# A change to a kernel

A Trainium2 kernel in raw Bass. Each change is traced through the code before it is run; then its result is given, and at the end why.

## The inputs

From the reference program:

~~~python
kernel_name = 'mk_prb_d2_jaxref_r4_6f8ba7'
~~~

The reference program's inputs, by name, type and shape:

~~~text
L0_attn_x: float32 [8, 512, 256]
L0_attn_Wq: float32 [256, 1024]
L0_attn_Wk: float32 [256, 1024]
L0_attn_Wv: float32 [256, 512]
L0_attn_Wa: float32 [256, 8]
L0_attn_Wb: float32 [256, 8]
L0_attn_Wg: float32 [256, 512]
L0_attn_Wo: float32 [512, 256]
L0_attn_A_log: float32 [8]
L0_attn_dt_bias: float32 [8]
L0_attn_conv_q: float32 [1024, 4]
L0_attn_conv_k: float32 [1024, 4]
L0_attn_conv_v: float32 [512, 4]
L0_attn_o_norm_w: float32 [64]
L0_ffn_q_nw: float32 [255, 256]
L0_ffn_q_nb: float32 [255]
L0_ffn_q_w1: float32 [256, 256, 16]
L0_ffn_q_b1: float32 [256, 16]
L0_ffn_q_w2: float32 [256, 16, 256]
L0_ffn_q_b2: float32 [256, 256]
L0_ffn_k_nw: float32 [255, 256]
L0_ffn_k_nb: float32 [255]
L0_ffn_k_w1: float32 [256, 256, 16]
L0_ffn_k_b1: float32 [256, 16]
L0_ffn_k_w2: float32 [256, 16, 256]
L0_ffn_k_b2: float32 [256, 256]
L0_ffn_v_nw: float32 [255, 256]
L0_ffn_v_nb: float32 [255]
L0_ffn_v_w1: float32 [256, 256, 16]
L0_ffn_v_b1: float32 [256, 16]
L0_ffn_v_w2: float32 [256, 16, 256]
L0_ffn_v_b2: float32 [256, 256]
L0_ffn_f_nw: float32 [255, 256]
L0_ffn_f_nb: float32 [255]
L0_ffn_f_w1: float32 [256, 256, 16]
L0_ffn_f_b1: float32 [256, 16]
L0_ffn_f_w2: float32 [256, 16, 256]
L0_ffn_f_b2: float32 [256, 256]
L1_attn_Wq: float32 [256, 256]
L1_attn_Wk: float32 [256, 256]
L1_attn_Wv: float32 [256, 256]
L1_attn_Wo: float32 [256, 256]
L1_ffn_attn_norm_w: float32 [256]
L1_ffn_ffn_norm_w: float32 [256]
L1_ffn_wq: float32 [256, 256]
L1_ffn_wk: float32 [64, 256]
L1_ffn_wv: float32 [64, 256]
L1_ffn_wo: float32 [256, 256]
L1_ffn_gate_w: float32 [8, 256]
L1_ffn_expert_w: float32 [8, 256, 256]
~~~

## The kernel

This version passes the check below. Parts that the changes do not touch are left out, as marked.

~~~python
import numpy as np
import concourse.bass as bass
from concourse import mybir
from concourse.alu_op_type import AluOpType as ALU
from contextlib import ExitStack
F32 = mybir.dt.float32
BF16 = mybir.dt.bfloat16
I32 = mybir.dt.int32
U32 = mybir.dt.uint32
ACT = mybir.ActivationFunctionType
AX = mybir.AxisListType
ds = bass.ds
P = 128
# ... lines 14 to 20 left out
H = 4
# ... lines 22 to 24 left out
def side_by_side(main, *others):
    due = [0.0] * len(others)
    for _ in main:
        for j, (steps, rate) in enumerate(others):
            due[j] += rate
            while due[j] >= 1:
                next(steps, None)
                due[j] -= 1
# ... lines 33 to 40 left out
class Kernel:
    def __init__(self, nc, ctx, dram):
        self.nc, self.ctx, self.dram = nc, ctx, dram
        self.open = None
        self.psum = ctx.enter_context(nc.psum_tensor("banks", [P, 8, 512], F32))
        self.bank = [self.psum[:, b, :] for b in range(8)]
        self.over = self.sem("stage_over")
        self.weights = self.sem("weights_loaded")
# ... lines 49 to 52 left out
    def sem(self, name):
        return self.ctx.enter_context(self.nc.semaphore(name))
    def sems(self, name, n=2):
        return [self.sem(f"{name}_{k}") for k in range(n)]
    def keep(self, name, shape, dt=F32):
        return self.ctx.enter_context(self.nc.sbuf_tensor("c_" + name, shape, dt))
    def scoped(self):
        if self.open is not None:
            self.open.close()
        self.open = ExitStack()
        return self.beside()
    def beside(self):
        return lambda name, shape, dt=F32: self.open.enter_context(self.nc.sbuf_tensor("s_" + name, shape, dt))
    def stage(self):
# ... lines 67 to 92 stand in the diff
        e.wait_ge(self.g.weights, self.END)
        e.sem_inc(g.over, 1)
    def vector(self, e):
        g = self.g
        e.wait_ge(self.g.weights, self.END)
        for t, source in ((g.identb, g.ident), (g.onesb, g.ones), (g.upperb, g.upper), (g.negm, g.negm_f), (g.neglb, g.negl)):
            e.tensor_copy(t[:], source[:]).then_inc(self.rounded, 1)
# ... lines 100 to 110 left out
class Norms:
    V, T, S = 29, 5, 5
    def __init__(self, g):
        self.g = g
        self.n = g.stage()
        own = g.scoped()
        two = lambda name, shape: [own(f"{name}_{k}", shape) for k in range(2)]
# ... lines 118 to 152 left out
    def vector_side(self, e, k, i):
        g, bk = self.g, self.g.bank[4 * k:4 * k + 4]
# ... lines 155 to 167 left out
        if i:
            e.wait_ge(self.on_tensor[k], t0 - self.T + 2)
# ... lines 170 to 184 left out
        if i:
            e.wait_ge(self.on_tensor[k], t0 - self.T + 4)
# ... lines 187 to 209 left out
    def scalar_side(self, e, k, i):
        g, bk, rs = self.g, self.g.bank[4 * k:4 * k + 4], self.rs[k]
        me, v, t0, s = self.on_scalar[k], self.V * i, self.T * i, self.S * i
        e.wait_ge(self.on_vector[k], v + 8)
        e.activation(rs[:, :, 0:1], self.mv[k][:, :, 1:2], ACT.Sqrt, bias=g.eps5[:, 0:1]).then_inc(me, 1)
# ... lines 215 to 218 left out
        e.activation(rs[:, :, 2:3], rs[:, :, 2:3], ACT.Sqrt, bias=g.eps5[:, 0:1]).then_inc(me, 1)
# ... lines 220 to 235 left out
        g, bk = self.g, self.g.bank[4 * k:4 * k + 4]
# ... lines 237 to 255 left out
    def tensor(self, e):
# ... lines 257 to 262 left out
        for k in range(2):
            e.wait_ge(self.on_tensor[k], self.T * N_BATCH // 2)
# ... lines 265 to 268 left out
class Decays:
    def __init__(self, g):
        self.g = g
        self.n = g.stage()
        sb = g.scoped()
# ... lines 274 to 277 left out
        self.ab_in, self.kinds_out = g.sem("decays_ab_loaded"), g.sem("decays_kinds_stored")
        self.logits, self.on_scalar, self.sums, self.made = (g.sem("decays_" + n) for n in ("logits", "scalar", "sums", "kinds_made"))
# ... lines 280 to 290 left out
        g, z, m, az, sp, gg, out, N, bk = self.g, self.z, self.m, self.az, self.sp, self.gg, self.out, self.N, self.g.bank
# ... lines 292 to 323 left out
    def scalar(self, e):
# ... lines 325 to 330 left out
        e.activation(az[:], az[:], ACT.Exp).then_inc(me, 1)
        e.wait_ge(me, 1)
        e.activation(sp[:], az[:], ACT.Ln, bias=g.one[:, 0:1]).then_inc(me, 1)
        e.activation(g.ea[:], g.alog[:], ACT.Exp).then_inc(me, 1)
        e.activation(m[:].rearrange("p (n h) -> p n h", h=HEADS), b_in, ACT.Sigmoid).then_inc(me, 1)
        e.wait_ge(self.logits, 9)
        for q in range(2):
            e.activation(out[:, q, 4], src(az, q), ACT.Exp).then_inc(me, 1)
            e.activation(out[:, q, 5], src(sp, q), ACT.Exp).then_inc(me, 1)
            e.activation(out[:, q, 6], src(self.z, q), ACT.Exp).then_inc(me, 1)
        e.wait_ge(me, 10)
        e.sem_inc(g.over, 1)
    def tensor(self, e):
        g, N, bk = self.g, self.N, self.g.bank
# ... lines 345 to 347 left out
        e.matmul(bk[1][:, 0:N], g.ones[:], self.gg[:], start=True, stop=True).then_inc(self.sums, 1)
# ... lines 349 to 353 left out
class Delta:
# ... lines 355 to 358 left out
    ITEMS = [("v", 0), ("v", 1)] + [(n, h) for h in range(H) for n in "kq"]
    STEPS, ITEM, GATE, VALUE, TURN = 50, 2, 22, 26, 30
    def __init__(self, g, routes):
        self.g = g
        self.n = g.stage()
        sb = g.scoped()
        self.routes = routes()
        self.w = sb("w_qkvg", [P, 2, KC, 1536])
        self.cw = sb("conv_w", [P, 2, 40])
        self.xT = sb("d_xT", [P, KC, SEQ])
        two = lambda n, shape: [sb(f"d_{n}{j}", shape) for j in range(2)]
        self.kd, self.sgw = two("kinds", [P, KINDS, TPB, H]), two("gate", [P, TPB, 256])
        self.kq = [sb(f"d_kq{j}", [P, H, 2, SEQ]) for j in range(3)]
        self.kdec, self.v = two("kdec", [P, TPB, H, P]), two("v", [P, TPB, H, 64])
# ... lines 373 to 382 stand in the diff
        sem = lambda n: g.sem("delta_" + n)
        self.xT_in, self.og_out = sem("xT_loaded"), sem("og_stored")
        self.kd_in = g.sems("delta_kinds_loaded")
        self.projected, self.gated, self.v_turned, self.k_turned, self.q_turned = (sem(n) for n in ("projected", "gated", "v_turned", "k_turned", "q_turned"))
# ... lines 387 to 395 stand in the diff
        return self.vT[:, h, :] if what == "v" else self.kq[n % 3][:, h, 0 if what == "k" else 1, :]
    def project_sync(self, e, n):
        D, par, b = self.g.dram, n % 2, n // 2
        for u in range(self.STEPS):
            if u == 0 and par == 0:
                if n:
                    e.wait_ge(self.gated, 2 * n)
                e.dma_start(self.xT[:], cols(D["xnT"], b)).then_inc(self.xT_in, 16)
            if u == self.GATE + 4:
                if n >= 2:
                    e.wait_ge(self.stepped, 28 * (n - 1))
                e.dma_start(self.kd[par][:].rearrange("p k t h -> p k (t h)"), D["kinds"][par, :, :, ds(b * TPB, TPB)].rearrange("p k t h -> p k (t h)")).then_inc(self.kd_in[par], 16)
# ... lines 408 to 411 left out
    def project_tensor(self, e, n):
        g, bk, par = self.g, self.g.bank, n % 2
        xT, w, vT, kq = self.xT, self.w, self.vT, self.kq[n % 3]
# ... lines 415 to 457 left out
    def project_scalar(self, e, n):
        g, bk, par, cw = self.g, self.g.bank, n % 2, self.cw
        for u in range(self.STEPS):
            j, i, q, r, t = self.at(u, self.ITEM + 1, 10), self.at(u, self.ITEM + 5, 9), self.at(u, self.GATE + 1, 2), self.at(u, self.VALUE + 1, 2), self.at(u, self.TURN + 1, 2 * TPB)
            if j is not None:
# ... lines 463 to 469 left out
                e.activation(self.dest(n, what, h), bk[6 + j % 2][:], ACT.Copy, scale=cw[:, par, k0 + 3:k0 + 4]).then_inc(self.tap0, 1)
# ... lines 471 to 475 left out
            if q is not None:
# ... lines 477 to 479 left out
                e.activation(self.sgw[par][:, 2 * q:2 * q + 2, :], bk[6][:].rearrange("p (t n) -> p t n", t=2), ACT.Silu).then_inc(self.gate_made, 1)
            if r is not None:
# ... lines 482 to 484 left out
                e.activation(self.v[par][:, 2 * r:2 * r + 2], bk[7 - r][:].rearrange("p (t h n) -> p t h n", t=2, h=H), ACT.Copy).then_inc(self.v_made, 1)
# ... lines 486 to 503 left out
    def project_vector(self, e, n):
        g, bk, par, cw = self.g, self.g.bank, n % 2, self.cw
        me, weights = self.scaled, self.kd[par][:, 2:4].rearrange("p k t h -> p k (t h)")
        for u in range(self.STEPS):
            j, t = self.at(u, self.ITEM + 2, 10), self.at(u, self.TURN + 2, 2 * TPB)
            if j is not None:
                what, h = self.ITEMS[j]
                k0, d = self.TAP[what] + 4 * h, self.dest(n, what, h)
                for a in (1, 2, 3):
# ... lines 513 to 516 left out
                    e.scalar_tensor_tensor(d[:, a:], bk[6 + j % 2][:, 0:SEQ - a], cw[:, par, k0 + 3 - a:k0 + 4 - a], d[:, a:], ALU.mult, ALU.add).then_inc(self.tap, 1)
            if t is not None and t % 2 == 0:
                t //= 2
                if t == 0:
                    e.wait_ge(self.kd_in[par], 16 * (n // 2 + 1))
                e.wait_ge(self.k_squared, 4 * n + t + 1)
                e.tensor_tensor(self.kdec[par][:, t], bk[7][:].rearrange("p (h n) -> p h n", h=H), self.kd[par][:, 5, t, :, None].broadcast_to((P, H, P)), ALU.mult).then_inc(self.kdec_made, 1)
            if u == self.TURN + 17:
# ... lines 525 to 528 left out
                e.tensor_scalar(self.eq[par][:], self.sums[:, 1], 1e-5, None, ALU.mult).then_inc(me, 1)
                e.wait_ge(me, 4 * n + 2)
                e.tensor_tensor(weights, weights, self.inv2[:, None, :].broadcast_to((P, 2, TPB * H)), ALU.mult).then_inc(me, 1)
            yield
    def project_gpsimd(self, e, n):
        g, par = self.g, n % 2
        gate, v = self.sgw[par][:].rearrange("p t (h v) -> p (t h) v", v=64), self.v[par][:].rearrange("p t h v -> p (t h) v")
        for u in range(self.STEPS):
            if u == self.GATE + 4:
                e.wait_ge(self.gate_made, 2 * n + 2)
                e.tensor_tensor(gate, gate, g.onw[:, None, :].broadcast_to((P, 16, 64)), ALU.mult).then_inc(self.gate_weighted, 1)
            if u == self.TURN + 19:
                e.wait_ge(self.v_made, 2 * n + 2)
# ... lines 542 to 552 stand in the diff
            ins = e.matmul(low[:, h * P:(h + 1) * P], kd[:, 0, t, h:h + 1].broadcast_to((P, P)), g.upper[:], start=False, stop=True, skip_group_check=True)
# ... lines 554 to 560 stand in the diff
        yield
        e.wait_ge(self.E_made, 4 * (2 * m + p) + 4)
        for h in (2, 3):
# ... lines 564 to 590 stand in the diff
                e.wait_ge(self.E_made, 4 * (2 * m + p) + h + 1)
                ins = e.scalar_tensor_tensor(M[:, h, :], b[:, c0:c0 + P], kd[:, 2, t, h:h + 1], E[:, h, :], ALU.mult, ALU.mult)
            if half:
                ins.then_inc(self.M_made, 1)
            elif n:
                e.wait_ge(self.O1, 4 * (n - 1) + t + 1)
# ... lines 597 to 711 stand in the diff
        kq, S = self.kq[n % 3], self.S
        for t in (2 * pair, 2 * pair + 1):
            s, m, p = 4 * n + t, 2 * n + pair, t % 2
            if t == 0:
                e.wait_ge(self.S_zero, n + 1)
            if s:
                e.wait_ge(self.stepped, 7 * s)
            e.wait_ge(self.silu, 10 * n + 10)
            for h in range(H):
                ins = e.matmul(bk[4][:, h * 64:h * 64 + 64], kq[:, h, 0, t * P:(t + 1) * P], S[:, h, :], start=True, stop=True)
            for h in range(H):
                ins = e.matmul(bk[4][:, 256 + h * 64:256 + h * 64 + 64], kq[:, h, 1, t * P:(t + 1) * P], S[:, h, :], start=True, stop=True)
            ins.then_inc(self.QS, 1)
# ... lines 725 to 733 stand in the diff
            e.wait_ge(self.stepped, 7 * s + 5)
            e.wait_ge(self.kdec_made, 4 * n + t + 1)
            for h in range(H):
                ins = e.matmul(bk[4][:, h * 64:h * 64 + 64], self.kdec[par][:, t, h, :], self.U[:, h, :], start=True, stop=True)
            for h in range(H):
                ins = e.matmul(bk[4][:, 256 + h * 64:256 + h * 64 + 64], self.Dm[t][:, h, :], self.U[:, h, :], start=True, stop=True)
            ins.then_inc(self.O1, 1)
            yield
            yield
        for _ in range(6 * pair):
            yield
    def state_vector(self, e, n, pair):
        bk, par = self.g.bank, n % 2
        kd, S, R, U, T1, o, o2, ss = self.kd[par], self.S, self.R, self.U, self.T1, self.o, self.o2, self.ss
# ... lines 748 to 750 left out
        for t in (2 * pair, 2 * pair + 1):
# ... lines 752 to 755 left out
            e.tensor_tensor(R[:], ps(4, 0), hb(4), ALU.mult).then_inc(me, 1)
            e.wait_ge(self.v_scaled, n + 1)
            e.wait_ge(me, 7 * s + 1)
            e.tensor_tensor(R[:], self.v[par][:, t], R[:], ALU.subtract).then_inc(me, 1)
# ... lines 760 to 765 left out
            e.wait_ge(self.Uh, s + 1)
# ... lines 767 to 774 left out
        if pair:
            yield
            e.wait_ge(self.o_squared, n + 1)
            e.tensor_reduce(ss[:], flat(o2), AX.X, ALU.add).then_inc(self.o_normed, 1)
            e.wait_ge(self.o_normed, 4 * n + 1)
            e.scalar_tensor_tensor(ss[:], ss[:], 1.0 / 64, self.eq[par][:], ALU.mult, ALU.add).then_inc(self.o_normed, 1)
# ... lines 781 to 785 left out
            e.tensor_tensor(flat(o2), flat(o), ss[:, :, None].broadcast_to((P, 16, 64)), ALU.mult).then_inc(self.o_normed, 1)
# ... lines 787 to 790 left out
        for _ in range(12):
# ... lines 792 to 799 left out
    def state_gpsimd(self, e, n, pair):
        flat = lambda t: t[:].rearrange("p t h v -> p (t h) v")
        par = n % 2
# ... lines 803 to 806 left out
        for _ in range(12):
            yield
        if pair:
# ... lines 810 to 817 left out
            e.tensor_tensor(flat(self.o2), flat(self.o2), self.sgw[par][:].rearrange("p t (h v) -> p (t h) v", v=64), ALU.mult).then_inc(self.o_gated, 1)
            yield
            yield
    def state_sync(self, e, n, pair):
        D, par = self.g.dram, n % 2
        for _ in range(12):
            yield
        if pair:
            for _ in range(5):
                yield
            e.wait_ge(self.o_gated, n + 1)
# ... lines 829 to 835 stand in the diff
        last = iter(())
        for n in range(self.CALLS):
# ... lines 838 to 848 stand in the diff
        finish(beside)
    def sync(self, e):
        g, D = self.g, self.g.dram
        e.wait_ge(g.over, 5 * self.n)
        e.dma_start(self.w[:].rearrange("p a c n -> p a (c n)"), D["w_qkvg"].rearrange("a p c n -> p a (c n)")).then_inc(g.weights, 16)
        e.dma_start(self.cw[:], D["conv_w"].rearrange("a p n -> p a n")).then_inc(g.weights, 16)
# ... lines 855 to 882 left out
class Routes:
    RT, V, SORT, PLACED = 8, 23, 44, 32
    ROUNDS = TILES // RT
    LEAD, RANKING, SEATING = 8, 28, 3 * (N_BATCH + 1)
    def __init__(self, g, trees, rows_in, cols_in, banks, before=None):
        self.g, self.trees, self.rows_in, self.cols_in = g, trees, rows_in, cols_in
        self.banks = [g.bank[b] for b in banks]
        own = g.beside()
        sb = lambda n, shape, dt=F32: own(f"r{trees[0]}_{n}", shape, dt)
# ... lines 892 to 900 left out
        if before is None:
            sem, sems = (lambda n: g.sem("routes_" + n)), (lambda n: g.sems("routes_" + n))
            self.tree_in, self.xT_in, self.logits, self.routed, self.counts, self.sorting, self.marked = (sem(n) for n in ("tree_loaded", "xT_loaded", "logits", "routed", "counts", "sorting", "marked"))
# ... lines 904 to 910 left out
    def steps_sync(self, e):
        D = self.g.dram
        for F in self.trees:
# ... lines 914 to 918 left out
            e.dma_start(self.nb[:], D["nb"][F][None, :].broadcast_to((P, LEAVES))).then_inc(self.tree_in, 16)
# ... lines 920 to 970 left out
    def leaves_vector(self, e, F, i):
# ... lines 972 to 976 left out
        for q in range(4):
            e.wait_ge(self.logits, 4 * r + q + 1)
            e.scalar_tensor_tensor(bit[:, 2 * q:2 * q + 2, :], self.banks[(4 * i + q) % len(self.banks)][:].rearrange("p (t n) -> p t n", t=2), -1.0, self.nb[:, None, :].broadcast_to((P, 2, LEAVES)), ALU.mult, ALU.is_lt).then_inc(me, 1)
# ... lines 980 to 1003 left out
        g, bank, me, s0 = self.g, self.banks[0], self.sorting, self.SORT * F
# ... lines 1005 to 1165 left out
class Segments:
    U, LAG = 9, 2
    COLUMNS_FROM = 6
    def __init__(self, g, trees, act, before=None):
        self.g, self.trees, self.act = g, trees, act
        self.n = g.stage()
        own, U = g.scoped(), self.U
        sb = lambda n, shape, dt=F32: own(f"q{trees[0]}_{n}", shape, dt)
# ... lines 1174 to 1179 left out
        if before is None:
            sem, sems = (lambda n: g.sem("segments_" + n)), (lambda n, k=2: g.sems("segments_" + n, k))
# ... lines 1182 to 1189 left out
        at = self.g.seg[0:1, Q // SEGS, what, Q % SEGS:Q % SEGS + self.U]
        _, values = self.g.nc.values_load_multi_w_load_instructions(at, engines=(e.engine,), min_val=0, max_val=(TOKENS - P, GROUPS - 1)[what], skip_runtime_bounds_check_because="each is a count of at most 32 comparisons less one, and one holds for every segment")
        return dict(zip(range(Q, Q + self.U), values))
    def ahead(self, n, step):
        at = n - self.COLUMNS_FROM - 2 * step
# ... lines 1195 to 1202 left out
        u, xs, bank = 8 * F + b, self.xs[b % 2], self.g.bank[6 + step % 2]
# ... lines 1204 to 1247 left out
    def sync(self, e):
        first, last = self.trees[0], self.trees[-1]
# ... lines 1250 to 1272 left out
    def tensor(self, e):
        g, bk, at = self.g, self.g.bank, {}
        first, last = self.trees[0], self.trees[-1]
# ... lines 1276 to 1305 left out
    def scalar(self, e):
        bk, first, last = self.g.bank, self.trees[0], self.trees[-1]
# ... lines 1308 to 1323 left out
    def vector(self, e):
        g, bk, at = self.g, self.g.bank, {}
        first, last = self.trees[0], self.trees[-1]
# ... lines 1327 to 1369 left out
class Attention:
    T0, V0, S0 = Norms.T * 4, Norms.V * 4, Norms.S * 4
    L0, R0, C0 = (4 * 16, 0, 0, 0), 4 * 16, 4 * 32
    T, V, S = 18, 23, 7
    def __init__(self, g):
        self.g = g
        self.n = g.stage()
        own = g.scoped()
        two = lambda name, shape: [own(f"a_{name}_{k}", shape) for k in range(2)]
# ... lines 1379 to 1407 left out
        g, bk = self.g, self.g.bank[4 * s:4 * s + 4]
# ... lines 1409 to 1457 left out
        g, bk, st = self.g, self.g.bank[4 * s:4 * s + 4], self.st[s]
# ... lines 1459 to 1500 left out
        g, D, bk, st, b = self.g, self.g.dram, self.g.bank[4 * s:4 * s + 4], self.st[s], 2 * i + s
# ... lines 1502 to 1512 left out
        for _ in range(2 * TPB):
# ... lines 1514 to 1536 left out
class Combine:
# ... lines 1538 to 1540 left out
    T, V, S, G = 9, 23, 8, 3
    END = Delta.END + 32
    def __init__(self, g):
        self.g = g
        self.n = g.stage()
        own = g.scoped()
        self.wo, self.w = own("b_wo", [P, 4, DIM]), own("b_w", [P, DIM])
        two = lambda name, shape: [own(f"b_{name}_{k}", shape) for k in range(2)]
# ... lines 1549 to 1579 left out
        g, bk = self.g, self.g.bank[4 * s:4 * s + 4]
# ... lines 1581 to 1596 left out
        for _ in range(12):
# ... lines 1598 to 1621 left out
        g, bk = self.g, self.g.bank[4 * s:4 * s + 4]
# ... lines 1623 to 1625 left out
        for _ in range(TPB):
# ... lines 1627 to 1678 left out
        g, D, bk, rs, b = self.g, self.g.dram, self.g.bank[4 * s:4 * s + 4], self.rs[s], 2 * i + s
# ... lines 1680 to 1686 left out
        for _ in range(TPB):
# ... lines 1688 to 1690 left out
        for _ in range(2 * TPB):
# ... lines 1692 to 1694 left out
        for _ in range(TPB):
# ... lines 1696 to 1735 left out
        for _ in range(17):
# ... lines 1737 to 1748 left out
class SecondLayer:
    NH, HD, NE = 4, 64, 8
    ROUNDS = 4 * N_BATCH
# ... lines 1752 to 1772 left out
    def __init__(self, g):
        self.g = g
        self.n = g.stage()
        sb, NH, HD, NE = g.scoped(), self.NH, self.HD, self.NE
        two = lambda name, shape: [sb(f"{name}{k}", shape) for k in range(2)]
# ... lines 1778 to 1785 left out
        self.at, self.aoT = two("g_at", [P, TPB, DIM]), sb("g_aoT", [P, KC, 256])
# ... lines 1787 to 1796 left out
        sem = lambda n: g.sem("second_" + n)
# ... lines 1798 to 1806 left out
        self.before = self.count()
# ... lines 1808 to 1815 left out
        before, n = {}, [0, 0]
# ... lines 1817 to 1821 left out
        for _ in range(3):
# ... lines 1823 to 1844 left out
    def scores_tensor(self, e, m, u):
        bk, qkT, j = self.g.bank, self.qkT[m // 4 % 2], m % 4
# ... lines 1847 to 1853 left out
        for t, a in self.MAXIMA[u]:
            W = (t + 1) * P
# ... lines 1856 to 1861 left out
        bk, qkT, j = self.g.bank, self.qkT[m // 4 % 2], m % 4
# ... lines 1863 to 1885 left out
    def grouped_tensor(self, e):
        g, turns, R = self.g, self.g.bank[4], self.ROUNDS
        for m in range(-1, R + 2):
            half = self.half_of(m)
# ... lines 1890 to 1932 left out
    def grouped_vector(self, e):
        g, psum, turns, R = self.g, self.g.psum, self.g.bank[4], self.ROUNDS
        for m in range(-1, R + 2):
            half = self.half_of(m)
# ... lines 1937 to 1968 left out
    def grouped_scalar(self, e):
        g, psum, R = self.g, self.g.psum, self.ROUNDS
        for m in range(-1, R + 2):
            half = self.half_of(m)
# ... lines 1973 to 1993 left out
        for _ in range(9 * (self.ROUNDS + 3)):
# ... lines 1995 to 2003 left out
        bk, aT = self.g.bank[6:8], self.aT
# ... lines 2005 to 2029 left out
        bk, qkT = self.g.bank[6:8], self.qkT[b % 2]
# ... lines 2031 to 2041 left out
        for _ in range(3):
# ... lines 2043 to 2052 left out
        g, bk, fT, made = self.g, self.g.bank[6:8], self.fT, self.made
# ... lines 2054 to 2113 left out
    def linear_vector(self, e, b):
        g, bk, ss, den, ex, qk = self.g, self.g.bank[6:8], self.ss, self.den, self.ex, self.qk
# ... lines 2116 to 2145 left out
        for k in range(8, 15):
            if k in self.VALUES:
                tiles, done = self.VALUES[k], pv + {11: 11, 13: 13, 14: 15}[k]
                first, last = tiles[0] % 2, tiles[-1] % 2 + 1
# ... lines 2150 to 2173 left out
        g, bk, ss, ex, qk = self.g, self.g.bank[6:8], self.ss, self.ex, self.qk
# ... lines 2175 to 2231 left out
        for _ in range(3):
# ... lines 2233 to 2238 left out
        for _ in range(12):
# ... lines 2240 to 2243 left out
    def experts_tensor(self, e, b):
        g, bk, NE, tT, h = self.g, self.g.bank[6:8], self.NE, self.tT, self.h[b % 2]
# ... lines 2246 to 2259 left out
        for _ in range(4):
            yield
        for k in range(8):
            t, half = k // 2, k % 2
# ... lines 2264 to 2269 left out
    def experts_vector(self, e, b):
        g, bk, NE, x1, rs, lg = self.g, self.g.bank[6:8], self.NE, self.x1, self.rs_e, self.lg
# ... lines 2272 to 2314 left out
        for k in range(8):
            t, half = k // 2, k % 2
            for q in range(2):
                here = self.before["e", b, 5 + k]
                e.wait_ge(self.made[q], here[q] + 1)
                if q:
                    e.wait_ge(self.freed[0], here[0] + 1)
# ... lines 2322 to 2330 left out
    def experts_scalar(self, e, b):
# ... lines 2332 to 2334 left out
        e.activation(self.tT[:, 0, :], g.bank[6], ACT.Copy, scale=self.w_e[:, 0:1]).then_inc(self.freed[0], 1)
# ... lines 2336 to 2339 left out
        e.activation(rs[:, 1, :], rs[:, 0, :], ACT.Sqrt, bias=g.eps6[:, 0:1], scale=1.0 / DIM).then_inc(me, 1)
        e.activation(self.junk[:], g.one[:, 0:1], ACT.Exp).then_inc(me, 1)
# ... lines 2342 to 2344 left out
        e.activation(cw[:, :, 1:2], cw[:, :, 0:1], ACT.Exp).then_inc(me, 1)
        for _ in range(8):
# ... lines 2347 to 2360 left out
        for _ in range(11):
            yield
    def walk(self, e, grouped, project, linear, experts):
        main, none = grouped(e), iter(())
        for _ in project(e, 0):
            pass
        for _ in range(9):
# ... lines 2368 to 2410 left out
def build(nc, shapes, out_shapes):
    with ExitStack() as ctx:
        dram = {n: nc.dram_tensor(n, s, dt, kind="ExternalInput").ap() for n, (s, dt) in shapes.items()}
        for n, s in out_shapes.items():
            dram[n] = nc.dram_tensor(n, s, F32, kind="ExternalOutput").ap()
        for n, (s, dt) in SCRATCH.items():
            dram[n] = nc.dram_tensor(n, s, dt, kind="Internal").ap()
# ... lines 2418 to 2424 left out
        block = ctx.enter_context(nc.Block())
# ... lines 2426 to 2441 left out
        @block.gpsimd
        def _(e):
            for stage in stages:
                stage.gpsimd(e)
def constants():
    r = np.arange(P)
    c = {"ident": np.eye(P, dtype=np.float32), "ones": np.ones((P, P), np.float32)}
    c["upper"] = (r[:, None] <= r[None, :]).astype(np.float32)
    c["negm"] = np.where(r[:, None] <= r[None, :], 0.0, -1e30).astype(np.float32)
    c["negl"] = np.ascontiguousarray(c["negm"].T)
# ... lines 2452 to 2465 stand in the diff
def lay_out(a):
    z = constants()
    z["x"] = a["L0_attn_x"].reshape(TOKENS, DIM)
    kp = lambda w: w.reshape(KC, P, -1).transpose(1, 0, 2)
    z["wab"] = kp(np.concatenate([a["L0_attn_Wa"], a["L0_attn_Wb"]], 1))
    q, k, v, gt = (a[f"L0_attn_W{n}"] for n in "qkvg")
    z["w_qkvg"] = np.stack([kp(np.concatenate([q[:, j * 512:][:, :512], k[:, j * 512:][:, :512], v[:, j * 256:][:, :256], gt[:, j * 256:][:, :256]], 1)) for j in range(2)])
    taps = lambda w, j, n: w[j * n * P:(j + 1) * n * P].reshape(n, P, 4).transpose(1, 0, 2).reshape(P, n * 4)
    z["conv_w"] = np.stack([np.concatenate([taps(a["L0_attn_conv_q"], j, 4), taps(a["L0_attn_conv_k"], j, 4), taps(a["L0_attn_conv_v"], j, 2)], 1) for j in range(2)])
# ... lines 2475 to 2477 left out
    z["nwT"] = np.stack([np.concatenate([kp(w.T), np.zeros((P, KC, 1), np.float32)], 2) for w in tree("nw")])
# ... lines 2479 to 2508 left out
~~~

## The check

Each version is built for the chip and then run in the instruction-level simulator with its race detector on. The run must end, and the outputs must be finite and agree with the reference within bounds. A version can fail by a data race, a semaphore race, a deadlock, NaN or inf, wrong values, a read of memory that it has not written, or a refusal by the build. The simulator fills memory that was never written with NaN and refuses most reads of bytes that still belong to an earlier tile.

## Change 1, to the kernel above

~~~diff
--- before.py
+++ after.py
@@ -67,26 +67,27 @@
         self.stages += 1
         return self.stages - 1
 class Constants:
-    LOADS = 14
+    LOADS = 15
     END = LOADS * 16
     def __init__(self, g):
         self.g, keep = g, g.keep
         self.n = g.stage()
         g.ident, g.upper, g.ones = (keep(n, [P, P]) for n in ("ident", "upper", "ones"))
-        g.mask = keep("mask", [P, 7, 2, P], U32)
+        g.mask, g.eye = keep("mask", [P, 5, 32], U32), keep("eye", [P, 32])
         g.tok = keep("tok", [P, TILES])
         g.seg = keep("seg", [P, 4, 2, 64], I32)
         g.even, g.iota, g.iota128 = keep("even", [P, P]), keep("iota", [P, 64]), keep("iota128", [P, 64])
         g.wab = keep("wab", [P, KC, 16])
         g.dtb, g.alog, g.onw = keep("L0_attn_dt_bias", [P, 8]), keep("L0_attn_A_log", [P, 8]), keep("L0_attn_o_norm_w", [P, 64])
-        g.negm_f, g.negl = keep("negm", [P, P]), keep("negl", [P, P])
         g.identb, g.onesb, g.upperb, g.negm, g.neglb = (keep(n, [P, P], BF16) for n in ("identb", "onesb", "upperb", "negmb", "neglb"))
         g.ea = keep("ea", [P, 8])
         g.eps5, g.eps6, g.one = keep("eps5", [P, 1]), keep("eps6", [P, 1]), keep("one", [P, 1])
         self.rounded = g.sem("constants_rounded")
+        own = g.scoped()
+        g.negm_f, g.negl = own("negm", [P, P]), own("negl", [P, P])
     def sync(self, e):
         g, D = self.g, self.g.dram
-        for t, n in ((g.ident, "ident"), (g.upper, "upper"), (g.ones, "ones"), (g.mask, "mask"), (g.wab, "wab"), (g.tok, "tok"), (g.negm_f, "negm"), (g.negl, "negl")):
+        for t, n in ((g.ident, "ident"), (g.upper, "upper"), (g.ones, "ones"), (g.mask, "mask"), (g.eye, "eye"), (g.wab, "wab"), (g.tok, "tok"), (g.negm_f, "negm"), (g.negl, "negl")):
             e.dma_start(t[:], D[n]).then_inc(self.g.weights, 16)
         for t, n in ((g.even, "even"), (g.iota, "iota"), (g.iota128, "iota128"), (g.dtb, "L0_attn_dt_bias"), (g.alog, "L0_attn_A_log"), (g.onw, "L0_attn_o_norm_w")):
             e.dma_start(t[:], D[n][None, :].broadcast_to((P, D[n].shape[0]))).then_inc(self.g.weights, 16)
@@ -373,10 +374,14 @@
         self.vT = sb("d_vT", [P, 2, SEQ])
         self.square, self.sums = sb("d_square", [P, 2, H, P]), sb("d_sums", [P, 2, TPB * H])
         self.norm, self.inv2, self.eq = sb("d_norm", [P, TPB * H]), sb("d_inv2", [P, TPB * H]), two("eq", [P, TPB * H])
-        self.M, self.X, self.W = (two(n, [P, H, P]) for n in ("M", "X", "W"))
-        self.E = self.W
+        self.M, self.X = (sb(n, [P, 2, H, P]) for n in ("d_M", "d_X"))
+        self.Mc, self.Xc = (sb(n, [P, 2 * H, 32]) for n in ("d_Mc", "d_Xc"))
+        self.XT = sb("d_XT", [P, 2, P])
+        self.TB = sb("d_TB", [P, 2, 4, H, 32])
+        self.E = two("E", [P, H, P])
+        self.T6 = self.E[1][64:P].rearrange("p h n -> p (h n)").rearrange("p (a n) -> p a n", n=64)
         self.Dm = [sb(f"d_DD{j}", [P, H, P]) for j in range(4)]
-        self.Pf = [sb(f"d_Pf{j}", [P, H, P]) for j in range(4)]
+        self.Pf = two("Pf", [P, 2, H, P])
         self.S, self.R, self.U, self.T1 = (sb(n, [P, H, 64]) for n in ("d_S", "d_R", "d_U", "d_T1"))
         self.o, self.o2 = sb("d_o", [P, TPB, H, 64]), sb("d_o2", [P, TPB, H, 64])
         self.ss = sb("d_ss", [P, TPB * H])
@@ -387,9 +392,9 @@
         self.tap0, self.silu, self.gate_made, self.v_made, self.norm_root = (sem(n) for n in ("tap0", "silu", "gate_made", "v_made", "norm_root"))
         self.tap, self.scaled, self.kdec_made = (sem(n) for n in ("tap", "scaled", "kdec_made"))
         self.k_squared, self.q_squared, self.v_scaled, self.gate_weighted = (sem(n) for n in ("k_squared", "q_squared", "v_scaled", "gate_weighted"))
-        self.G, self.E_made, self.KQ, self.M_made, self.D_made, self.ones_set, self.MT = (sem(n) for n in ("G", "E_made", "KQ", "M_made", "D_made", "ones_set", "MT"))
-        self.AX, self.W_made, self.XAX, self.X_made, self.WP, self.P_made = (sem(n) for n in ("AX", "W_made", "XAX", "X_made", "WP", "P_made"))
-        self.P_begun, self.X_turned, self.P_copied = (sem(n) for n in ("P_begun", "X_turned", "P_copied"))
+        self.G, self.E_made, self.KQ, self.M_made, self.D_made = (sem(n) for n in ("G", "E_made", "KQ", "M_made", "D_made"))
+        self.M_split, self.M_split2, self.eye_set, self.Xc_made, self.X_split, self.X_split2 = (sem(n) for n in ("M_split", "M_split2", "eye_set", "Xc_made", "X_split", "X_split2"))
+        self.X_turned, self.T_made, self.Z_made, self.B_made, self.P_half, self.P_made, self.zeroed = (sem(n) for n in ("X_turned", "T_made", "Z_made", "B_made", "P_half", "P_made", "zeroed"))
         self.S_zero, self.QS, self.Uh, self.O1, self.stepped = (sem(n) for n in ("S_zero", "QS", "Uh", "O1", "stepped"))
         self.o_squared, self.o_normed, self.o_root, self.o_gated = (sem(n) for n in ("o_squared", "o_normed", "o_root", "o_gated"))
     def dest(self, n, what, h):
@@ -542,11 +547,17 @@
                 e.wait_ge(self.norm_root, n + 1)
                 e.tensor_tensor(v, v, self.norm[:, :, None].broadcast_to((P, TPB * H, 64)), ALU.mult).then_inc(self.v_scaled, 1)
             yield
+    def setup_banks(self, p):
+        return (self.g.bank[3], self.g.bank[1]) if p == 0 else (self.g.bank[2], self.g.bank[0])
     def setup_tensor(self, e, n, t):
-        g, bk, par, m, p = self.g, self.g.bank, n % 2, 2 * n + t // 2, t % 2
-        kd, kq, low, high = self.kd[par], self.kq[n % 3], bk[2 * p], bk[2 * p + 1]
+        g, par, m, p = self.g, n % 2, 2 * n + t // 2, t % 2
+        kd, kq = self.kd[par], self.kq[n % 3]
+        low, high = self.setup_banks(p)
         if m:
-            e.wait_ge(self.W_made, 12 * m - 1 + p)
+            if p == 0:
+                e.wait_ge(self.D_made, 2 * (m - 1) + 1)
+            else:
+                e.wait_ge(self.P_half, m)
         e.matmul(low[:].rearrange("p (h n) -> p h n", h=H), g.identb[:], g.negm[:, None, :].broadcast_to((P, H, P)), start=True, stop=False, skip_group_check=True)
         e.wait_ge(self.kd_in[par], 16 * (n // 2 + 1))
         for h in range(H):
@@ -554,7 +565,10 @@
         ins.then_inc(self.G, 1)
         e.wait_ge(self.silu, 10 * n + 10)
         if m:
-            e.wait_ge(self.P_made, 2 * (m - 1) + p + 1)
+            if p == 0:
+                e.wait_ge(self.B_made, 7 * m)
+            else:
+                e.wait_ge(self.P_made, m)
         for h in (0, 1):
             ins = e.matmul(high[:, h * 256:h * 256 + 256].rearrange("p (a n) -> p a n", a=2), kq[:, h, 0, t * P:(t + 1) * P], kq[:, h, :, t * P:(t + 1) * P], start=True, stop=True)
         ins.then_inc(self.KQ, 1)
@@ -564,27 +578,27 @@
             ins = e.matmul(low[:, (h - 2) * 256:(h - 2) * 256 + 256].rearrange("p (a n) -> p a n", a=2), kq[:, h, 0, t * P:(t + 1) * P], kq[:, h, :, t * P:(t + 1) * P], start=True, stop=True)
         ins.then_inc(self.KQ, 1)
         yield
-        e.wait_ge(self.M_made, 2 * m + p + 1)
+    def setup_scalar(self, e, n, t):
+        par, m, p = n % 2, 2 * n + t // 2, t % 2
+        low, _ = self.setup_banks(p)
+        if m and p == 0:
+            e.wait_ge(self.D_made, 2 * (m - 1) + 1)
+        elif m:
+            e.wait_ge(self.Z_made, 6 * m)
+        e.wait_ge(self.G, 2 * m + p + 1)
         for h in range(H):
-            ins = e.transpose(high[:, h * P:(h + 1) * P], self.M[p][:, h, :], g.ident[:])
-        ins.then_inc(self.MT, 1)
-        yield
-    def setup_scalar(self, e, n, t):
-        bk, par, m, p = self.g.bank, n % 2, 2 * n + t // 2, t % 2
-        e.wait_ge(self.G, 2 * m + p + 1)
-        if m:
-            e.wait_ge(self.D_made, 2 * (m - 1) + p + 1)
-        for h in range(H):
-            e.activation(self.E[p][:, h, :], bk[2 * p][:, h * P:(h + 1) * P], ACT.Exp, bias=self.kd[par][:, 1, t, h:h + 1]).then_inc(self.E_made, 1)
-        yield
+            e.activation(self.E[p][:, h, :], low[:, h * P:(h + 1) * P], ACT.Exp, bias=self.kd[par][:, 1, t, h:h + 1]).then_inc(self.E_made, 1)
         yield
         yield
     def setup_vector(self, e, n, t):
-        g, bk, par, m, p = self.g, self.g.bank, n % 2, 2 * n + t // 2, t % 2
-        kd, E, M = self.kd[par], self.E[p], self.M[p]
+        g, par, m, p = self.g, n % 2, 2 * n + t // 2, t % 2
+        kd, E, M = self.kd[par], self.E[p], self.M[:, p]
+        low, high = self.setup_banks(p)
         e.wait_ge(self.scaled, 4 * n + 4)
+        if m and p == 0:
+            e.wait_ge(self.T_made, 6 * m)
         for half in range(2):
-            b = bk[2 * p + 1 - half]
+            b = low if half else high
             e.wait_ge(self.KQ, 4 * m + 2 * half + p + 1)
             for h in (2 * half, 2 * half + 1):
                 c0 = (h % 2) * 256
@@ -597,115 +611,185 @@
             ins = e.tensor_tensor(self.Dm[t][:, 2 * half:2 * half + 2, :], b[:].rearrange("p (h a n) -> p h a n", h=2, a=2)[:, :, 1, :], E[:, 2 * half:2 * half + 2, :], ALU.mult)
             if half:
                 ins.then_inc(self.D_made, 1)
-            else:
-                yield
-        e.wait_ge(self.ones_set, 2 * (2 * m + p) + 2)
-        e.wait_ge(self.M_made, 2 * m + p + 1)
-        e.copy_predicated(self.Pf[t][:], g.mask[:, 0, 0, None, :].broadcast_to((P, H, P)), M[:]).then_inc(self.P_begun, 1)
-        yield
-        e.wait_ge(self.MT, 2 * m + p + 1)
-        e.copy_predicated(self.X[p][:], g.mask[:, 0, 1, None, :].broadcast_to((P, H, P)), bk[2 * p + 1][:].rearrange("p (h n) -> p h n", h=H)).then_inc(self.X_made, 1)
-        yield
-    def setup_gpsimd(self, e, n, t):
-        g, m, p = self.g, 2 * n + t // 2, t % 2
-        yield
-        if m:
-            e.wait_ge(self.AX, 12 * m - 1 + p)
-            e.wait_ge(self.X_turned, 10 * m - 1 + p)
-        e.tensor_copy(self.X[p][:], g.ident[:, None, :].broadcast_to((P, H, P))).then_inc(self.ones_set, 1)
-        if n:
-            e.wait_ge(self.Uh, 4 * (n - 1) + t + 1)
-        e.tensor_copy(self.Pf[t][:], g.ident[:, None, :].broadcast_to((P, H, P))).then_inc(self.ones_set, 1)
-        yield
-        yield
+            yield
+    def block(self, a, b, k):
+        return a[32 * b:32 * b + 32].rearrange("p c h n -> p (c h) n")[:, :, 32 * k:32 * k + 32]
     def invert_tensor(self, e, n, pair):
         g, bk, m = self.g, self.g.bank, 2 * n + pair
+        M, X, Mc, Xc, XT, TB, Pf = self.M, self.X, self.Mc, self.Xc, self.XT, self.TB, self.Pf[pair]
         both = [self.setup_tensor(e, n, 2 * pair + p) for p in range(2)]
-        for _ in range(3):
+        for _ in range(2):
             for p in range(2):
                 next(both[p])
                 yield
-        for l in range(1, 7):
-            last = l == 6
-            nW = 64 if last else P
-            for p in range(2):
-                a, b = bk[2 * p], bk[2 * p + 1]
-                e.wait_ge(self.X_made, 12 * m + 2 * (l - 1) + p + 1)
+        yield
+        yield
+        for l in range(1, 6):
+            e.wait_ge(self.Xc_made, 6 * m + l + 1)
+            for c in range(2):
+                ins = e.transpose(bk[1][:, c * P:(c + 1) * P], Xc[:, c * H:(c + 1) * H, :].rearrange("p h n -> p (h n)"), g.ident[:])
+            ins.then_inc(self.X_turned, 1)
+            e.wait_ge(self.X_split, 5 * m + l)
+            e.wait_ge(self.X_split2, 6 * m + l)
+            if m == 0 and l == 1:
+                e.wait_ge(self.zeroed, 2)
+            for c in range(2):
                 for h in range(H):
-                    ins = e.matmul(a[:, h * P:h * P + nW], self.M[p][:, h, :], self.X[p][:, h, 0:nW], start=True, stop=True)
-                ins.then_inc(self.AX, 1)
-                if l > 1:
+                    if l < 5:
+                        ins = e.matmul(bk[0][32 * h:32 * h + 32, c * P:(c + 1) * P], Mc[:, c * H + h, :], X[:, c, h, :], start=True, stop=True)
+                for b in (0, 2) if l == 5 else ():
                     for h in range(H):
-                        ins = e.transpose(b[:, h * P:(h + 1) * P], self.X[p][:, h, :], g.ident[:])
-                    ins.then_inc(self.X_turned, 1)
-                yield
-            for p in range(2):
-                a, b, Pf, W = bk[2 * p], bk[2 * p + 1], self.Pf[2 * pair + p], self.W[p]
-                e.wait_ge(self.W_made, 12 * m + 2 * (l - 1) + p + 1)
-                if l == 1:
-                    e.wait_ge(self.P_begun, 2 * m + p + 1)
-                else:
-                    e.wait_ge(self.P_copied, 10 * m + 2 * (l - 2) + p + 1)
-                if not last:
-                    for h in range(H):
-                        ins = e.matmul(a[:, h * P:(h + 1) * P], Pf[:, h, :], W[:, h, :], start=True, stop=True)
-                    ins.then_inc(self.XAX, 1)
-                else:
-                    for h in range(H):
-                        ins = e.matmul(b[0:64, h * 64:(h + 1) * 64], W[:, h, 0:64], Pf[:, h, 64:P], start=True, stop=True)
-                    ins.then_inc(self.WP, 1)
-            yield
+                        a = (2 * c + b // 2) * 32
+                        ins = e.matmul(bk[0][32 * h:32 * h + 32, a:a + 32], M[:, c, h, 32 * b + 32:32 * b + 64], X[:, c, h, 32 * b:32 * b + 32], start=True, stop=True)
+            ins.then_inc(self.T_made, 1)
+            yield
+            yield
+            e.wait_ge(self.B_made, 7 * m + l)
+            for c in range(2):
+                for b in range(4) if l < 5 else (1, 3):
+                    ins = e.matmul(bk[2][32 * b:32 * b + 32, c * P:(c + 1) * P], XT[:, c, 32 * b:32 * b + 32], TB[:, c, b if l < 5 else b - 1].rearrange("p h n -> p (h n)"), start=True, stop=True)
+            ins.then_inc(self.Z_made, 1)
+            yield
+            yield
+        e.wait_ge(self.X_split2, 6 * m + 6)
+        for c in range(2):
+            for h in range(H):
+                a = (c * H + h) * 64
+                ins = e.matmul(bk[0][64:P, a:a + 64], M[0:64, c, h, 64:P], X[0:64, c, h, 0:64], start=True, stop=True)
+        ins.then_inc(self.T_made, 1)
+        for c in range(2):
+            for h in range(H):
+                ins = e.transpose(bk[1 + c][:, h * P:(h + 1) * P], X[:, c, h, :], g.ident[:])
+            ins.then_inc(self.X_turned, 1)
+        yield
+        yield
+        e.wait_ge(self.B_made, 7 * m + 7)
+        e.wait_ge(self.P_half, m + 1)
+        for c in range(2):
+            for h in range(H):
+                a = (c * H + h) * 64
+                ins = e.matmul(bk[0][0:64, a:a + 64], self.T6[:, c * H + h, :], Pf[64:P, c, h, 64:P], start=True, stop=True)
+        ins.then_inc(self.Z_made, 1)
+        yield
+        yield
     def invert_scalar(self, e, n, pair):
         bk, m = self.g.bank, 2 * n + pair
+        M, X, Mc, Xc, XT, TB = self.M, self.X, self.Mc, self.Xc, self.XT, self.TB
         both = [self.setup_scalar(e, n, 2 * pair + p) for p in range(2)]
-        for _ in range(3):
+        for _ in range(2):
             for p in range(2):
                 next(both[p])
                 yield
-        for l in range(1, 7):
-            nW = 64 if l == 6 else P
-            yield
-            for p in range(2):
-                if l > 1:
-                    e.wait_ge(self.XAX, 10 * m + 2 * (l - 2) + p + 1)
-                elif m:
-                    e.wait_ge(self.WP, 2 * (m - 1) + p + 1)
-                e.wait_ge(self.AX, 12 * m + 2 * (l - 1) + p + 1)
-                e.activation(self.W[p][:, :, 0:nW], bk[2 * p][:].rearrange("p (h n) -> p h n", h=H)[:, :, 0:nW], ACT.Copy).then_inc(self.W_made, 1)
-                if l > 1:
-                    e.wait_ge(self.X_turned, 10 * m + 2 * (l - 2) + p + 1)
-                    e.activation(self.Pf[2 * pair + p][:], bk[2 * p + 1][:].rearrange("p (h n) -> p h n", h=H), ACT.Copy).then_inc(self.P_copied, 1)
-            yield
-            yield
+        e.wait_ge(self.M_made, 2 * m + 2)
+        for b in (2, 3):
+            ins = e.activation(Mc[32 * b:32 * b + 32], self.block(M, b, b), ACT.Copy)
+        ins.then_inc(self.M_split2, 1)
+        yield
+        self.split_scalar(e, m, 0)
+        yield
+        for l in range(1, 6):
+            yield
+            e.wait_ge(self.X_turned, 7 * m + l)
+            e.activation(XT[:], bk[1][:, 0:256].rearrange("p (c n) -> p c n", c=2), ACT.Copy)
+            e.wait_ge(self.T_made, 6 * m + l)
+            if m == 0 and l == 1:
+                e.wait_ge(self.zeroed, 2)
+            for h in range(H):
+                r = slice(32 * h, 32 * h + 32)
+                if l < 5:
+                    ins = e.activation(TB[r, :, :, h, :].rearrange("p c b n -> p (c b) n"), bk[0][r, 0:256].rearrange("p (a n) -> p a n", n=32), ACT.Copy)
+                else:
+                    ins = e.activation(TB[r].rearrange("p c (b k) h n -> p (c b) k h n", k=2)[:, :, 0, h, :], bk[0][r, 0:128].rearrange("p (a n) -> p a n", n=32), ACT.Copy)
+            ins.then_inc(self.B_made, 1)
+            yield
+            yield
+            if l < 5:
+                self.split_scalar(e, m, l)
+            else:
+                e.wait_ge(self.Z_made, 6 * m + 5)
+                for b in (1, 3):
+                    ins = e.activation(self.block(X, b, b - 1), bk[2][32 * b:32 * b + 32, 0:256].rearrange("p (a n) -> p a n", n=32), ACT.Copy)
+                ins.then_inc(self.X_split2, 1)
+            yield
+        yield
+        e.wait_ge(self.T_made, 6 * m + 6)
+        e.activation(self.T6[:], bk[0][64:P, :].rearrange("p (a n) -> p a n", n=64), ACT.Copy).then_inc(self.B_made, 1)
+        if n:
+            e.wait_ge(self.Uh, 4 * (n - 1) + 2 * pair + 1)
+        e.wait_ge(self.X_turned, 7 * m + 6)
+        e.activation(self.Pf[pair][:, 0], bk[1][:].rearrange("p (h n) -> p h n", h=H), ACT.Copy).then_inc(self.B_made, 1)
+        yield
+        yield
+        yield
+    def split_scalar(self, e, m, l):
+        e.wait_ge(self.Xc_made, 6 * m + l + 2)
+        if l == 0:
+            e.wait_ge(self.zeroed, m + 1 if m else 1)
+        for b in (2, 3):
+            ins = e.activation(self.block(self.X, b, b), self.Xc[32 * b:32 * b + 32], ACT.Copy)
+        ins.then_inc(self.X_split2, 1)
     def invert_vector(self, e, n, pair):
         g, bk, m = self.g, self.g.bank, 2 * n + pair
         both = [self.setup_vector(e, n, 2 * pair + p) for p in range(2)]
-        for _ in range(3):
+        for _ in range(2):
             for p in range(2):
                 next(both[p])
                 yield
-        for l in range(1, 7):
-            yield
-            yield
-            for p in range(2):
-                a, b, Pf = bk[2 * p], bk[2 * p + 1], self.Pf[2 * pair + p]
-                if l < 6:
-                    e.wait_ge(self.XAX, 10 * m + 2 * (l - 1) + p + 1)
-                    e.copy_predicated(self.X[p][:], g.mask[:, l, 1, None, :].broadcast_to((P, H, P)), a[:].rearrange("p (h n) -> p h n", h=H)).then_inc(self.X_made, 1)
-                else:
-                    e.wait_ge(self.P_copied, 10 * m + 2 * 4 + p + 1)
-                    e.wait_ge(self.WP, 2 * m + p + 1)
-                    e.tensor_copy(Pf[0:64, :, 64:P], b[0:64, 0:256].rearrange("p (h n) -> p h n", h=H)).then_inc(self.P_made, 1)
-            yield
+        Xc, XT, Pf = self.Xc, self.XT[:].rearrange("p c (b n) -> p (c b) n", n=32), self.Pf[pair]
+        mask = lambda l: g.mask[:, l, None, :].broadcast_to((P, 2 * H, 32))
+        e.wait_ge(self.M_made, 2 * m + 2)
+        for b in (0, 1):
+            ins = e.tensor_copy(self.Mc[32 * b:32 * b + 32], self.block(self.M, b, b))
+        ins.then_inc(self.M_split, 1)
+        yield
+        e.wait_ge(self.M_split, m + 1)
+        e.wait_ge(self.M_split2, m + 1)
+        e.transpose(XT, self.Mc[:]).then_inc(self.Xc_made, 1)
+        e.wait_ge(self.eye_set, m + 1)
+        e.wait_ge(self.Xc_made, 6 * m + 1)
+        e.copy_predicated(Xc[:], mask(0), XT).then_inc(self.Xc_made, 1)
+        self.split_vector(e, m, 0)
+        yield
+        for l in range(1, 6):
+            yield
+            yield
+            yield
+            if l < 5:
+                e.wait_ge(self.Z_made, 6 * m + l)
+                e.copy_predicated(Xc[:], mask(l), bk[2][:, 0:256].rearrange("p (a n) -> p a n", n=32)).then_inc(self.Xc_made, 1)
+                self.split_vector(e, m, l)
+            yield
+        yield
+        if n:
+            e.wait_ge(self.Uh, 4 * (n - 1) + 2 * pair + 2)
+        e.wait_ge(self.X_turned, 7 * m + 7)
+        e.tensor_copy(Pf[:, 1], bk[2][:].rearrange("p (h n) -> p h n", h=H)).then_inc(self.P_half, 1)
+        yield
+        yield
+        e.wait_ge(self.Z_made, 6 * m + 6)
+        e.tensor_copy(Pf[0:64].rearrange("p c h n -> p (c h) n")[:, :, 64:P], bk[0][0:64, :].rearrange("p (a n) -> p a n", n=64)).then_inc(self.P_made, 1)
+        yield
+    def split_vector(self, e, m, l):
+        e.wait_ge(self.Xc_made, 6 * m + l + 2)
+        if l == 0:
+            e.wait_ge(self.zeroed, m + 1 if m else 1)
+        for b in (0, 1):
+            ins = e.tensor_copy(self.block(self.X, b, b), self.Xc[32 * b:32 * b + 32])
+        ins.then_inc(self.X_split, 1)
     def invert_gpsimd(self, e, n, pair):
-        both = [self.setup_gpsimd(e, n, 2 * pair + p) for p in range(2)]
-        for _ in range(3):
-            for p in range(2):
-                next(both[p])
-                yield
-        for l in range(1, 7):
-            yield
-            yield
+        m = 2 * n + pair
+        X = self.X[:].rearrange("p c h n -> p (c h) n").rearrange("p a (b k n) -> p a b k n", b=2, k=2)
+        if m == 0:
+            for t in (self.X, self.TB):
+                e.memset(t[:], 0.0).then_inc(self.zeroed, 1)
+        else:
+            e.wait_ge(self.X_turned, 7 * m)
+            for b in range(2):
+                ins = e.memset(X[:, :, b, 0, :], 0.0)
+            ins.then_inc(self.zeroed, 1)
+            e.wait_ge(self.X_split2, 6 * m)
+        e.tensor_copy(self.Xc[:], self.g.eye[:, None, :].broadcast_to((P, 2 * H, 32))).then_inc(self.eye_set, 1)
+        for _ in range(6 + 24):
             yield
     def state_tensor(self, e, n, pair):
         bk, par = self.g.bank, n % 2
@@ -725,9 +809,9 @@
             yield
             yield
             e.wait_ge(self.stepped, 7 * s + 3)
-            e.wait_ge(self.P_made, 2 * m + p + 1)
+            e.wait_ge(self.P_made, m + 1)
             for h in range(H):
-                ins = e.matmul(bk[4][:, h * 64:h * 64 + 64], self.Pf[t][:, h, :], self.R[:, h, :], start=True, stop=True)
+                ins = e.matmul(bk[4][:, h * 64:h * 64 + 64], self.Pf[pair][:, p, h, :], self.R[:, h, :], start=True, stop=True)
             ins.then_inc(self.Uh, 1)
             yield
             yield
@@ -829,7 +913,7 @@
             e.dma_start(rows(D["og"], n // 2)[:, :, par * 256:par * 256 + 256], self.o2[:].rearrange("p t h v -> p t (h v)")).then_inc(self.og_out, 16)
             yield
     def invert_sync(self, e, n, pair):
-        for _ in range(6 + 18):
+        for _ in range(6 + 24):
             yield
     def walk(self, e, project, invert, state, beside):
         finish(project(e, 0))
@@ -838,11 +922,11 @@
             ahead = project(e, n + 1) if n + 1 < self.CALLS else iter(())
             main, here = invert(e, n, 0), state(e, n, 0)
             side_by_side((next(main) for _ in range(6)), (last, 0.5), (ahead, 0.67))
-            side_by_side(main, (last, 0.84), (ahead, 1.0), (beside, 0.82))
+            side_by_side(main, (last, 0.64), (ahead, 0.8), (beside, 0.62))
             finish(last)
             main = invert(e, n, 1)
             side_by_side((next(main) for _ in range(6)), (ahead, 1.34))
-            side_by_side(main, (here, 0.67), (ahead, 1.12), (beside, 0.82))
+            side_by_side(main, (here, 0.5), (ahead, 0.8), (beside, 0.62))
             finish(here, ahead)
             last = state(e, n, 1)
         finish(last)
@@ -2452,14 +2536,12 @@
     c["even"] = 2.0 * r.astype(np.float32)
     c["iota"] = np.arange(64).astype(np.float32)
     c["iota128"] = (128 * np.arange(64)).astype(np.float32)
-    mask = np.zeros((P, 7, 2, P), np.uint32)
-    for l in range(7):
-        m = 1 << l
-        low = (r // m) % 2 == 0
-        same = (r[:, None] // (2 * m)) == (r[None, :] // (2 * m))
-        mask[:, l, 0] = same & low[:, None] & ~low[None, :]
-        mask[:, l, 1] = mask[:, l, 0].T
-    c["mask"] = mask
+    b, mask = np.arange(32), np.zeros((4, 32, 5, 32), np.uint32)
+    for l in range(5):
+        low = (b >> l) % 2 == 1
+        mask[:, :, l] = (b[:, None] >> l + 1 == b[None, :] >> l + 1) & low[:, None] & ~low[None, :]
+    c["mask"] = mask.reshape(P, 5, 32)
+    c["eye"] = np.tile(np.eye(32, dtype=np.float32), (4, 1))
     c["tok"] = (P * np.arange(TILES)[None, :] + r[:, None]).astype(np.float32)
     c["ones_row"] = (r % 32 == 16).astype(np.float32)[:, None]
     return c
~~~

### Trace

1. Hunks in order.
- Constants: `LOADS` 14 to 15; mask becomes [P,5,32], `eye` is new, and negm_f/negl move to a scope.
- Delta buffers: joint M and X [P,2,H,P], compact Mc/Xc, XT, TB, separate E, T6 over `E[1][64:P]`, Pf by pair.
- Semaphores renamed.
- Setup: banks (3,1) and (2,0), new waits.
- Invert: 32-wide blocks, then 64, on banks 0, 1, 2.
- State: reads `Pf[pair][:, p, h]` after P_made m+1.
- Walk: new rates.
- Host constants: mask and eye.

2. Constants. The loads number 9 + 6 = 15, so END = 240 is right. `eye` lands under the same semaphore. The printed rounding reads negm_f after `wait_ge(self.g.weights, self.END)`. The scope's bytes go to the next stage; whether Norms waits on `over` there is in left-out lines, although Constants does increment `over`. Space per partition: Delta's new arrays add 7168 bytes, while constants shed 6528 + 1024 and add 128, so the Delta total falls by 256.

3. Does the algebra hold? M is upper and A = Mᵀ. Mc keeps the diagonal 32-blocks, and the Vector 32x32 transpose gives A's blocks. Masks take rows with bit l set and columns with it clear, in the same group. For l<5, `Mc[:, c*H+h, :]` times block-diagonal X puts A X for head h at partitions 32h. TB spreads this block-diagonally over h. XT columns 32b..32b+31 times `TB[:, c, b]` then give X(AX) at rows 32b, columns (c h n), which is the layout of Xc.

4. l=5: M columns 32b+32.. times X block b (b = 0, 2) fill bank 0 columns 0:128. TB blocks 0 and 2 take them, and Z rows 32 and 96 go into `block(X, b, b - 1)`. Every byte read from the banks was written this turn. Last level: T6 = A21 X11 at partitions 64..127, and T6ᵀ times Pf[64:,64:] is X21ᵀ, copied to Pf[0:64, 64:]. Both operands start at partition 64. Output partitions start at 0/32/64/96 throughout. Values agree.

5. Counts per m.
- Xc_made: transpose, mask 0, four levels = 6.
- X_split 5; X_split2 5 + 1 = 6.
- X_turned 5 + 2 = 7; T_made 6; Z_made 6; B_made 5 + 2 = 7.
- P_half and P_made 1 each.

For m=0, l=1 tensor waits Xc_made 2, X_split 1, X_split2 1. For m=1, l=3 it waits 10, 8, 9. At the end of m=1 it waits X_split2 12, B_made 14 and P_half 2. All match.

6. `zeroed` is different: m=0 posts 2, and each later m posts one. After the memset of m=1 it is 3, yet the split waits `m + 1 if m else 1`, that is 2, which m=0 already met. Can the split write X's diagonal before the memset clears that column block? Follow another path. Vector, before `copy_predicated(Xc[:], mask(0), XT)`, waits `eye_set, m + 1`. That is posted by the `tensor_copy` into Xc, which gpsimd issues after both memsets. The Trainium skill's GPSIMD page says each Q7 core starts instruction N+1 only after finishing its share of N, and that completion needs all eight cores with writes drained. So eye_set m+1 implies the memset is done.

7. Vector's split follows that wait. Scalar's split waits Xc_made 6m+2, posted after it, and tensor waits the same count. All users of the cleared bytes are therefore ordered through eye_set; the short count is redundant. For m=0, 1 covers X and 2 covers TB, both posted in order.

8. Can the memset or the eye copy clobber readers of m-1? X_turned 7m follows the last transposes, and PE completes matmuls in order, so the T6 matmul is over. Xc's readers are PE transposes, vector splits (tensor waited X_split 5m before X_turned 7m), and scalar splits (X_split2 6m). Ordered.

9. Bank reuse at m≥1.
- Bank 3: setup waits D_made 2(m-1)+1, the last read of low for p=0.
- Bank 1: B_made 7m, the Pf copy.
- Bank 2: P_half m.
- Bank 0: P_made m.

Inside the loop, transposes to bank 1 and T into bank 0 come after B_made of the previous level, which tensor waited for. Z into bank 2 comes after Xc_made, or after X_split2 6m+6 for the final transposes. No PE write meets a reader in the same bank.

10. T6 shares E[1]. The T6 copy waits T_made 6m+6, far behind vector's D reads through Xc_made. The next E[1] write waits `Z_made, 6 * m`, the matmul that reads T6. E[0] waits D_made. M for p=0 waits T_made 6m; Mc on scalar waits M_made 2m+2, posted after that. XT, rewritten by vector's transpose, follows its own wait on Z_made 6m from the previous pair.

11. Pf: scalar waits Uh 4(n-1)+2pair+1 and vector +2, the last state matmuls on those halves. The final partial copy waits Z_made 6m+6, which tensor posts after both B_made 7m+7 and P_half m+1. State waits P_made m+1, which covers all three writes.

12. Is there a cycle? Each engine yields 6 + 20 + 4 = 30. Per level, tensor T is in slot 0, scalar B in slot 1, tensor Z in slot 2, vector and scalar splits in slot 3. Tail: tensor 26, copies 27, tensor 28, vector 29. Each wait looks to an earlier slot, or to the same slot on another engine without looping. State(n-1,1) finishes before invert(n,1), so its Uh and O1 waits can be met. The project stream advances 4 + 19 = 23 steps before `finish(last)`, short of the kinds load at step 26.

13. Weighing: the arithmetic, the counts and the bank turns close. The riskiest access is the per-pair memset of X against the splits, since its own semaphore wait is one short; `e.wait_ge(self.eye_set, m + 1)` closes it. Unseen remain Norms' start and any other use of negm_f or negl. The forecast is a pass, with a data race as the main alternative.

Verdict before the run: it passes the check (chance of passing: 75 in 100).

### Result

The version passed the check.

## Why change 1 passed

A near version failed with a data race:

~~~text
RaceCondition: Serialization hazard (Pool instruction with Q7 core 2 reading SBUF partitions 32-47 then Pool instruction with Q7 core 0 reading SBUF partitions 32-47): the earlier instruction is Pool instruction #11 and engine Pool is only synchronized with Pool instructions through #4 when the current instruction issues; two Q7 cores both reading, or both writing, the same 16 SBUF partitions at the same time can corrupt data and hang the Pool engine (seen on trn2 hardware). Make the Pool engine wait for the earlier instruction's completion before it issues the current one.
Earlier instruction:
[cut]
~~~

From that version to this one (the hunks that bear on the fault; 5 others are left out):

~~~diff
--- before.py
+++ after.py
@@ -740,6 +738,10 @@
         Xc, XT, Pf = self.Xc, self.XT[:].rearrange("p c (b n) -> p (c b) n", n=32), self.Pf[pair]
         mask = lambda l: g.mask[:, l, None, :].broadcast_to((P, 2 * H, 32))
-        yield
-        e.wait_ge(self.M_split, 2 * m + 1)
+        e.wait_ge(self.M_made, 2 * m + 2)
+        for b in (0, 1):
+            ins = e.tensor_copy(self.Mc[32 * b:32 * b + 32], self.block(self.M, b, b))
+        ins.then_inc(self.M_split, 1)
+        yield
+        e.wait_ge(self.M_split, m + 1)
         e.wait_ge(self.M_split2, m + 1)
         e.transpose(XT, self.Mc[:]).then_inc(self.Xc_made, 1)
@@ -747,4 +749,5 @@
         e.wait_ge(self.Xc_made, 6 * m + 1)
         e.copy_predicated(Xc[:], mask(0), XT).then_inc(self.Xc_made, 1)
+        self.split_vector(e, m, 0)
         yield
         for l in range(1, 6):
@@ -755,4 +758,5 @@
                 e.wait_ge(self.Z_made, 6 * m + l)
                 e.copy_predicated(Xc[:], mask(l), bk[2][:, 0:256].rearrange("p (a n) -> p a n", n=32)).then_inc(self.Xc_made, 1)
+                self.split_vector(e, m, l)
             yield
         yield
@@ -766,46 +770,26 @@
         e.tensor_copy(Pf[0:64].rearrange("p c h n -> p (c h) n")[:, :, 64:P], bk[0][0:64, :].rearrange("p (a n) -> p a n", n=64)).then_inc(self.P_made, 1)
         yield
+    def split_vector(self, e, m, l):
+        e.wait_ge(self.Xc_made, 6 * m + l + 2)
+        if l == 0:
+            e.wait_ge(self.zeroed, m + 1 if m else 1)
+        for b in (0, 1):
+            ins = e.tensor_copy(self.block(self.X, b, b), self.Xc[32 * b:32 * b + 32])
+        ins.then_inc(self.X_split, 1)
     def invert_gpsimd(self, e, n, pair):
-        g, m = self.g, 2 * n + pair
-        M, X, Mc, M5, Xc = self.M, self.X, self.Mc, self.M5, self.Xc
+        m = 2 * n + pair
+        X = self.X[:].rearrange("p c h n -> p (c h) n").rearrange("p a (b k n) -> p a b k n", b=2, k=2)
         if m == 0:
-            for t in (X, self.TB, M5):
+            for t in (self.X, self.TB):
                 e.memset(t[:], 0.0).then_inc(self.zeroed, 1)
         else:
             e.wait_ge(self.X_turned, 7 * m)
-            for b in (1, 3):
-                e.memset(self.block(X, b, b - 1), 0.0)
+            for b in range(2):
+                ins = e.memset(X[:, :, b, 0, :], 0.0)
+            ins.then_inc(self.zeroed, 1)
             e.wait_ge(self.X_split2, 6 * m)
-        e.tensor_copy(Xc[:], g.eye[:, None, :].broadcast_to((P, 2 * H, 32))).then_inc(self.eye_set, 1)
-        for _ in range(4):
-            yield
-        e.wait_ge(self.M_made, 2 * m + 2)
-        for b in (0, 1):
-            ins = e.tensor_copy(Mc[32 * b:32 * b + 32], self.block(M, b, b))
-        ins.then_inc(self.M_split, 1)
-        yield
-        self.split_gpsimd(e, m, 0)
-        if m == 0:
-            e.wait_ge(self.zeroed, 3)
-        for b in (0, 2):
-            ins = e.tensor_copy(M5[32 * b:32 * b + 32], self.block(M, b, b + 1))
-        ins.then_inc(self.M_split, 1)
-        yield
-        for l in range(1, 6):
-            yield
-            yield
-            yield
-            if l < 5:
-                self.split_gpsimd(e, m, l)
-            yield
-        for _ in range(4):
-            yield
-    def split_gpsimd(self, e, m, l):
-        e.wait_ge(self.Xc_made, 6 * m + l + 2)
-        if m == 0 and l == 0:
-            e.wait_ge(self.zeroed, 3)
-        for b in (0, 1):
-            ins = e.tensor_copy(self.block(self.X, b, b), self.Xc[32 * b:32 * b + 32])
-        ins.then_inc(self.X_split, 1)
+        e.tensor_copy(self.Xc[:], self.g.eye[:, None, :].broadcast_to((P, 2 * H, 32))).then_inc(self.eye_set, 1)
+        for _ in range(6 + 24):
+            yield
     def state_tensor(self, e, n, pair):
         bk, par = self.g.bank, n % 2
~~~

The easiest place to break was Pool's partition split. The rule comes from the message: two Q7 cores reading, or both writing, the same 16 partitions without a completion wait between is a hazard. Pool's cores count from the operand's start partition.

The near version ran `e.tensor_copy(Mc[32 * b:32 * b + 32], self.block(M, b, b))` for b = 0, 1 on Pool, and `split_gpsimd` likewise. At b = 1 the operand starts at 32, so core 0 reads 32-47. A Pool instruction over all 128 partitions gives 32-47 to core 2. The message names core 2 then core 0. The printed ids do not map to lines; the likely pair is a full-height Pool read, such as the `g.eye` copy, then one of these b = 1 copies. The `Mc` copies' wait on `M_made` covered the data, not the earlier Pool instruction's completion. The `Xc_made` wait in `split_gpsimd` does reach the `g.eye` copy, through vector's `e.wait_ge(self.eye_set, m + 1)`, but not necessarily Pool work issued after that copy.

This version gives those copies to `invert_vector` and `split_vector`. What stays in `invert_gpsimd` is `e.memset(t[:], 0.0)`, `e.memset(X[:, :, b, 0, :], 0.0)` and the `eye_set` copy, all from partition 0 over 128. Each core keeps its own 16 partitions. The other Pool operations printed also start at 0; those in left-out lines are unseen. A chip run is not run.

The trace in hindsight. The forecast was right. The deciding step was 6, with 7: it found that `zeroed` ends at 3 after m = 1 while the split waits for 2, and closed that through `eye_set, m + 1`. Its argument that each core finishes "its share of N" before N+1, and that completion needs all eight cores, carries the memset to `eye_set`. No step checked Pool's start partitions, the risk the near run shows. The recounts in steps 2, 5 and 12 hold (256 bytes less, nine counters, 30 yields, 23 steps). Step 2 left Norms' start to left-out lines; the pass settles that doubt for the simulator.

To carry over. When a change puts or moves work on Pool, check that neighbouring Pool instructions give each Q7 core the same partitions, counting cores from each operand's start partition. Where the starts differ, look for a wait on the earlier Pool instruction's completion.
